# A change to a kernel

A Trainium2 kernel in raw Bass. Each change is traced through the code before it is run; then its result is given, and at the end why.

## The inputs

From the reference program:

~~~python
kernel_name = 'mk_recurrent_d1_jaxref_r4_507147'
_drawn_inputs = setup_inputs
def setup_inputs(seed: int=0):
    np.random.seed(seed)
    _w = jnp.asarray
    def _L0_attn_setup():
        import jax, jax.numpy as jnp
        import numpy as np
        import math
        NUM_RFS = 256
        DIM = 256
        OUT_DIM = 256
        B, S = (4, 512)
        def _rfs(xw, ab, AB, gs):
            dot_products = jnp.einsum('...d,rd->...r', xw, ab[:, None] * gs)
            correction = (0.5 * jnp.sum(xw * xw, axis=-1))[..., None] * (ab * ab)
            return 1.0 / math.sqrt(NUM_RFS) * AB * jnp.exp(dot_products - correction)
        key = jax.random.key(seed)
        k1, k2, k3, k4 = jax.random.split(key, 4)
        x = jax.random.normal(k1, (B, S, DIM), dtype=jnp.float32) * 0.03
        input_weights = jax.random.normal(k2, (OUT_DIM, DIM), dtype=jnp.float32) * 0.03
        xis = jax.random.uniform(k3, (NUM_RFS,), dtype=jnp.float32) * 0.5
        proj_matrix = jax.random.normal(k4, (NUM_RFS, DIM), dtype=jnp.float32)
        return {'x': x, 'input_weights': input_weights, 'xis': xis, 'proj_matrix': proj_matrix}
    _L0_attn_in = _L0_attn_setup()
    def _L0_ffn_setup():
        import jax, jax.numpy as jnp
        import numpy as np
        D_IN, D_HID = (256, 1024)
        def _ternary(key, shape):
            return jax.random.randint(key, shape, -1, 2).astype(jnp.float32)
        def _tlin(x, w, s):
            return jnp.einsum('bsi,oi->bso', x, w) * s
        key = jax.random.key(seed)
        ks = jax.random.split(key, 12)
        inv = lambda fan: 1.0 / np.sqrt(fan).astype(np.float32)
        return {'x': jax.random.normal(ks[0], (4, 512, D_IN), dtype=jnp.float32), 'w1_w': _ternary(ks[1], (D_HID, D_IN)), 'w1_s': jax.random.uniform(ks[2], (D_HID,), dtype=jnp.float32) * inv(D_IN), 'w2_w': _ternary(ks[3], (D_HID, D_IN)), 'w2_s': jax.random.uniform(ks[4], (D_HID,), dtype=jnp.float32) * inv(D_IN), 'h1_w': _ternary(ks[5], (D_HID, D_HID)), 'h1_s': jax.random.uniform(ks[6], (D_HID,), dtype=jnp.float32) * inv(D_HID), 'h2_w': _ternary(ks[7], (D_HID, D_HID)), 'h2_s': jax.random.uniform(ks[8], (D_HID,), dtype=jnp.float32) * inv(D_HID), 'w3_w': _ternary(ks[9], (D_IN, D_HID)), 'w3_s': jax.random.uniform(ks[10], (D_IN,), dtype=jnp.float32) * inv(D_HID)}
    _L0_ffn_in = _L0_ffn_setup()
    _d = {'L0_attn_x': _L0_attn_in['x'], 'L0_attn_input_weights': _L0_attn_in['input_weights'], 'L0_attn_xis': _L0_attn_in['xis'], 'L0_attn_proj_matrix': _L0_attn_in['proj_matrix'], 'L0_ffn_w1_w': _L0_ffn_in['w1_w'], 'L0_ffn_w1_s': _L0_ffn_in['w1_s'], 'L0_ffn_w2_w': _L0_ffn_in['w2_w'], 'L0_ffn_w2_s': _L0_ffn_in['w2_s'], 'L0_ffn_h1_w': _L0_ffn_in['h1_w'], 'L0_ffn_h1_s': _L0_ffn_in['h1_s'], 'L0_ffn_h2_w': _L0_ffn_in['h2_w'], 'L0_ffn_h2_s': _L0_ffn_in['h2_s'], 'L0_ffn_w3_w': _L0_ffn_in['w3_w'], 'L0_ffn_w3_s': _L0_ffn_in['w3_s']}
    _x0 = _d['L0_attn_x']
    _d['L0_attn_x'] = jax.random.normal(jax.random.fold_in(jax.random.key(seed), 1), (8, 1024, 256), dtype=_x0.dtype)
    del _x0
    return _d
def setup_inputs(seed=0):
    import zlib
    import numpy as np
    out = dict(_drawn_inputs(seed))
    spreads = {}
    factors = {}
    for name, (base, spread) in spreads.items():
        noise = np.random.default_rng([zlib.crc32(name.encode()), seed]).standard_normal(out[name].shape)
        drawn = base * np.exp(spread * noise) if base else spread * noise
        out[name] = jnp.asarray(drawn.astype(out[name].dtype))
    for name, factor in factors.items():
        out[name] = (out[name] * factor).astype(out[name].dtype)
    return out
~~~

## The kernel

This version passes the check below. Parts that the changes do not touch are left out, as marked.

~~~python
from contextlib import ExitStack
import concourse.bass as bass
from concourse import mybir
P = 128
D = 256
H = 1024
R = 256
T = 512
NB = T // P
KD = D // P
KH = H // P
Q = KH // 2
RSQRT_SEED = float(0x5F3759DF)
ALU = mybir.AluOpType
ACT = mybir.ActivationFunctionType
F32 = mybir.dt.float32
F32R = mybir.dt.float32r
I32 = mybir.dt.int32
PIECES = ["A11", "A21", "A12", "A22", "S2", "S3", "S4", "S1"]
RING = 8
FLAG_TILE = 7
COUNT = 256
WEIGHTS = 2 * D * H + 2 * H * H + H * D
FAST = [("A11", "b11"), ("A12", "b21"), ("S2", "t2"), ("S1", "t1"), ("S3", "t3"), ("S4", "b22"), ("A22", "t4")]
FAST_ADDS = [False, False, True, False, True, True, True]
SUMS = {"t1": ("b12", "b11"), "t2": ("b22", "t1"), "t3": ("b22", "b12"), "t4": ("b21", "t2")}
class Lane:
    def __init__(self, sem):
        self.sem, self.count, self.todo, self.passed = sem, 0, [], {}
        self.always, self.closing = self.todo, []
    def wait(self, *tokens):
        for sem, value in tokens:
            if self.passed.get(id(sem), 0) < value:
                self.passed[id(sem)] = value
                self.todo.append(lambda e, s=sem, v=value: e.wait_ge(s, v))
    def run(self, make):
        self.todo.append(make)
    def mark(self, make):
        self.count += 1
        self.todo.append(lambda e: make(e).then_inc(self.sem, 1))
        return self.sem, self.count
    def close(self):
        self.todo = self.closing
    def part(self):
        self.todo = []
    def play(self, engine, flag, ready):
        for make in self.always:
            make(engine)
        engine.wait_ge(*ready)
        value = engine.value_load(flag)
        for make in self.closing:
            make(engine)
        with engine.If(value > 0):
            for make in self.todo:
                make(engine)
class Port:
    def __init__(self, sem):
        self.sem, self.count = sem, 0
    def send(self, lane, dst, src, **how):
        self.count += 16
        lane.todo.append(lambda e: e.dma_start(dst, src, **how).then_inc(self.sem, 16))
        return self.sem, self.count
    @property
    def token(self):
        return self.sem, self.count
def build(nc, x, win, proj, cols_in, w3s_in, wT, out):
    NH = x.shape[0] // T
    NT = NH // 2
    with ExitStack() as ctx:
        def sb(name, shape, dt=F32):
            return ctx.enter_context(nc.sbuf_tensor(name, shape, dt))
        def sem(name):
            return ctx.enter_context(nc.semaphore(name))
        w3s = sb("w3s", [P, 2, D])
        cols = sb("cols", [P, 34])
        ident = sb("ident", [P, P])
# ... lines 77 to 87 left out
        amp = sb("amp", [P, 3, KD])
        with ExitStack() as first:
            def sf(name, shape, dt=F32):
                return first.enter_context(nc.sbuf_tensor(name, shape, dt))
            with ExitStack() as before_f:
                early = before_f.enter_context(nc.sbuf_tensor("early", [P, 2 * Q, T], F32))
            F = sf("F", [P, 2 * KD, 2, T], F32R)
# ... lines 95 to 97 left out
            PT = sf("PT", [P, KD, R])
            WS = sf("WS", [P, KD, D])
# ... lines 100 to 115 left out
        ps = ctx.enter_context(nc.psum_tensor("ps", [P, 8, T], F32))
        hs = [nc.dram_tensor(f"hs{layer}", [Q, P, len(PIECES), T], F32).ap() for layer in range(2)]
        q_h = nc.dram_tensor("q_h", [NH, P, NB], F32).ap()
        z_h = nc.dram_tensor("z_h", [2, 4, 32, NB * KD, 4, 32], F32).ap()
        s_h = nc.dram_tensor("s_h", [NH, P, NB, D], F32).ap()
# ... lines 121 to 123 left out
        pe, act, dve, pool = (Lane(sem(n)) for n in ("s_pe", "s_act", "s_dve", "s_pool"))
        sp = Lane(None)
        def port(name):
            return Port(sem(name))
        d_x = [port(f"d_x{j}") for j in range(2)]
        d_res, d_cols, d_pj, d_wi, d_w3s, d_w3 = (port(n) for n in ("d_res", "d_cols", "d_pj", "d_wi", "d_w3s", "d_w3"))
# ... lines 130 to 143 left out
        def scale_col(layer, m):
            return cols[:, 8 * layer + m:8 * layer + m + 1]
        xis = cols[:, 32:34]
        free = [[] for _ in range(8)]
        def cast(dst, src, *tokens, func=ACT.Identity, scale=1.0):
            act.wait(*tokens)
            return act.mark(lambda e: e.activation(dst, src, func, scale=scale))
        def vv(dst, a, b, op, *tokens):
            dve.wait(*tokens)
            return dve.mark(lambda e: e.tensor_tensor(dst, a, b, op))
        def vs(dst, a, s1, s2, op0, op1, *tokens):
            dve.wait(*tokens)
            if op1 is None:
                return dve.mark(lambda e: e.tensor_scalar(dst, a, s1, None, op0))
            return dve.mark(lambda e: e.tensor_scalar(dst, a, s1, s2, op0, op1))
        def vst(dst, a, scalar, b, op0, op1, *tokens):
            dve.wait(*tokens)
            return dve.mark(lambda e: e.scalar_tensor_tensor(out=dst, in0=a, scalar=scalar, in1=b, op0=op0, op1=op1))
        def vcopy(dst, src, *tokens):
            dve.wait(*tokens)
            return dve.mark(lambda e: e.tensor_copy(dst, src))
        def mm(dst, stat, mov, start, stop, loose=False):
            pe.run(lambda e: e.matmul(dst, stat, mov, start=start, stop=stop, skip_group_check=loose))
        def mm_mark(dst, stat, mov, start, stop, loose=False):
            return pe.mark(lambda e: e.matmul(dst, stat, mov, start=start, stop=stop, skip_group_check=loose))
        def group(dst, terms, first=True, last=True, loose=False):
            for n, (stat, mov) in enumerate(terms[:-1]):
                mm(dst, stat, mov, first and n == 0, False, loose)
            stat, mov = terms[-1]
            return mm_mark(dst, stat, mov, first and len(terms) == 1, last, loose)
        def turn(dst, src, blk, n=NB):
            for b in range(n):
                def one(e, b=b):
                    return e.transpose(dst[:, b * P:(b + 1) * P], src[:, b, blk * P:(blk + 1) * P], ident[:, :])
                if b + 1 < n:
                    pe.run(one)
            return pe.mark(one)
        xin_free = [[], []]
        xn_done, norm_done, xT_hi, xT_lo, qrow_done, xT_free, xTf_done, z_stored = {}, {}, {}, {}, {}, {}, {}, {}
        xTf = [v[:, :, :].rearrange("p b d -> p (b d)").rearrange("p (k t) -> p k t", k=KD) for v in xin]
# ... lines 184 to 186 left out
        def load_x(h):
            sp.wait(*xin_free[h % 2])
            return d_x[h % 2].send(sp, xin[h % 2][:, :, :], x_h[h])
        def stats_tasks(halves):
            n0, n1 = 4 * (halves[0] % 2), 4 * (halves[-1] % 2) + 4
            var, y, u, q = (sm[:, i, n0:n1] for i in range(4))
            box = {}
            def means(h, b):
                i = 4 * (h % 2) + b
                if b == 0:
                    dve.wait(d_x[h % 2].token)
                dve.run(lambda e: e.bn_stats(st[:, i, :], xin[h % 2][:, b, :]))
                box["st"] = dve.mark(lambda e: e.bn_stats(st[:, i + 1, :], xin[h % 2][:, b + 1, :]))
            def aggregate():
                dve.wait(box["st"])
                for i in range(n0, n1):
                    box["mv"] = dve.mark(lambda e, i=i: e.bn_aggr(mv[:, i, :], st[:, i, :]))
            def seed():
                a = vs(var, mv[:, n0:n1, 1], 1e-5, None, ALU.add, None, box["mv"])
                a = vs(y.bitcast(I32), var.bitcast(I32), 1, None, ALU.logical_shift_right, None, a)
                box["y"] = vs(y.bitcast(I32), y.bitcast(I32), -1.0, RSQRT_SEED, ALU.mult, ALU.add, a)
            def newton():
                a = vst(u, y, -0.5, y, ALU.mult, ALU.mult, box["y"])
                a = vv(u, u, var, ALU.mult, a)
                box["y"] = vst(y, u, 1.5, y, ALU.add, ALU.mult, a)
            def normalise(h, b):
                j = h % 2
                for c in (b, b + 1):
                    xn_done[h, c] = vs(xin[j][:, c, :], xin[j][:, c, :], mv[:, 4 * j + c, 0:1], sm[:, 1, 4 * j + c:4 * j + c + 1],
                                    ALU.subtract, ALU.mult, box["y"])
            def norms():
                a = vv(q, mv[:, n0:n1, 1], y, ALU.mult, box["y"], *(q_stored[h % 2] for h in halves if q_stored[h % 2]))
                box["q"] = vst(q, q, -0.5 * D, y, ALU.mult, ALU.mult, a)
            out = [lambda h=h, b=b: means(h, b) for h in halves for b in (0, 2)]
            out += [aggregate, seed, newton, newton, newton]
            out += [lambda h=h, b=b: normalise(h, b) for h in halves for b in (0, 2)]
            out += [norms]
            for h in halves:
                norm_done[h] = lambda: box["q"]
            return out
        def turn_rows(h, banks):
            j = h % 2
            pe.wait(*free[banks[0]], *free[banks[1]])
            turned = [None] * KD
            for b in range(NB):
                pe.wait(xn_done[h, b])
                for kd in range(KD):
                    def one(e, b=b, kd=kd):
                        return e.transpose(ps[:, banks[kd], b * P:(b + 1) * P], xin[j][:, b, kd * P:(kd + 1) * P], ident[:, :])
                    turned[kd] = pe.mark(one) if b == NB - 1 else pe.run(one)
            for kd in range(KD):
                hi = cast(xT[j][:, kd, 0, :], ps[:, banks[kd], :], turned[kd], *xT_free.get(h - 2, []))
                xT_lo[h] = vv(xT[j][:, kd, 1, :], ps[:, banks[kd], :], xT[j][:, kd, 0, :].bitcast(F32), ALU.subtract, hi)
            for kd in range(KD):
                xTf_done[h] = vcopy(xTf[j][:, kd, :], ps[:, banks[kd], :], turned[-1])
                free[banks[kd]] = [xTf_done[h]]
        def rows_out(h):
            j = h % 2
            pool.wait(xn_done[h, NB - 1], *([d_zin[j].token] if h - 2 in z_stored else []))
            for c in range(4):
                z_stored[h] = d_zout[j].send(pool, z_h[j][:, :, :, c, :].rearrange("a i n j -> i n a j"),
                                             xin[j][32 * c:32 * c + 32, :, :].rearrange("i b (k a j) -> i (b k) a j", k=KD, a=4))
        def rows_in(h):
            j = h % 2
            pool.wait(z_stored[h], *xT_free[h - 2])
            d_zin[j].send(pool, xT[j][:, :, 1, :].bitcast(F32), z_h[j].rearrange("a i n c j -> (a i) (n c j)").rearrange("p (c t) -> p c t", c=2))
        def turn_blocks(h):
            j = h % 2
            dve.wait(d_zin[j].token)
            for kd in range(KD):
                src = xT[j][:, :, 1, :].bitcast(F32).rearrange("p c (b k n) -> p c b k n", b=2, k=KD)[:, :, :, kd, :]
                dst = xTf[j][:, kd, :].rearrange("p (c b n) -> p c b n", c=2, b=2)
                xTf_done[h] = dve.mark(lambda e, dst=dst, src=src: e.transpose(dst, src))
            xT_hi[h] = cast(xT[j][:, :, 0, :], xTf[j][:, :, :], xTf_done[h], *xT_free[h - 2])
        def split_rows(h):
            j = h % 2
            xT_lo[h] = vv(xT[j][:, :, 1, :], xTf[j][:, :, :], xT[j][:, :, 0, :].bitcast(F32), ALU.subtract, xT_hi[h])
        def norms_out(h):
            sp.wait(norm_done[h]())
            q_stored[h % 2] = d_qout[h % 2].send(sp, q_h[h], sm[:, 3, 4 * (h % 2):4 * (h % 2) + 4])
        def norms_in(h):
            j = h % 2
            sp.wait(q_stored[j], *qrow_free[j])
            qrow_done[h] = d_qin[j].send(sp, qrow[j], q_h[h].rearrange("p b -> (p b)").partition_broadcast(P))
        def w12_ready(m):
            return [d_w12[2 * n + m // Q].token for n in range(2)]
        def gated_step(h, m, pair, dst, *tokens):
            j = h % 2
            pe.wait(xT_lo[h], *w12_ready(m), *free[pair[0]])
            a = group(ps[:, pair[0], :], [(w1[:, k, m * P:(m + 1) * P], xT[j][:, k, g, :]) for k in range(KD) for g in range(2)])
            pe.wait(*free[pair[1]])
            b = group(ps[:, pair[1], :], [(w2[:, k, m * P:(m + 1) * P], xT[j][:, k, g, :]) for k in range(KD) for g in range(2)])
            i = at_stage[0] % 2
            at_stage[0] += 1
            silu = cast(stage[i][:, :], ps[:, pair[0], :], a, *stage_free[i], func=ACT.Silu, scale=scale_col(0, m))
            free[pair[0]] = [silu]
            done = vst(dst, ps[:, pair[1], :], scale_col(1, m), stage[i][:, :], ALU.mult, ALU.mult, b, silu, *tokens)
            free[pair[1]] = [done]
            stage_free[i] = [done]
            return done
        def dots(h, banks, place):
            j = h % 2
            for r in range(KD):
                pe.wait(xTf_done[h], *free[banks[r]])
                tok = group(ps[:, banks[r], :], [(PT[:, kd, r * P:(r + 1) * P], xTf[j][:, kd, :]) for kd in range(KD)])
                i = at_stage[0] % 2
                at_stage[0] += 1
                ex = vst(stage[i][:, :].rearrange("p (b q) -> p b q", b=NB), qrow[j][:, :].rearrange("p (q b) -> p b q", b=NB), ab2[:, r:r + 1],
                         ps[:, banks[r], :].rearrange("p (b q) -> p b q", b=NB), ALU.mult, ALU.add,
                         tok, qrow_done[h], *stage_free[i])
                free[banks[r]] = [ex]
                feat[h] = cast(quad[place][:, KD * j + r, :], stage[i][:, :], ex, *quad_free[place], func=ACT.Exp)
                stage_free[i] = [feat[h]]
            qrow_free[j] = [ex]
            xin_free[j] = [tok]
        f_free, feat, mixed, mix_done = [], {}, {}, {}
        s_free = [[], []]
        yt_free, res_free = [], []
        def mix(h, banks, place):
            j = h % 2
            pe.wait(feat[h], ws_done[0])
            for b in range(NB):
                bank = banks[b // 2]
# ... lines 310 to 319 left out
        def in_rows(v, i):
            return v[:, 2 * i:2 * i + 2, :].rearrange("p a b -> p (a b)")
        ws_done = [None]
# ... lines 323 to 327 left out
        def feed():
# ... lines 329 to 335 left out
            if n < 2 * len(FAST) * Q and p < Q and (layer, name) != (1, "A22"):
# ... lines 337 to 339 left out
                return
            sp.wait(piece_stored[layer, k, name if p < Q else "sums"])
            sp.wait(*ring_free[n % RING])
            fed_by[n] = d_ring[n % RING].send(sp, ring[n % RING][:, :].bitcast(F32), src)
# ... lines 344 to 366 left out
        def high(i, src, g, *tokens):
            return cast(slots[i][:, 2 * g:2 * g + 2, 0, :], src[:, 2 * g:2 * g + 2, :], *tokens, *slot_free[i])
        def low(i, src, g, hi):
            return vv(slots[i][:, 2 * g:2 * g + 2, 1, :], src[:, 2 * g:2 * g + 2, :],
                      slots[i][:, 2 * g:2 * g + 2, 0, :].bitcast(F32), ALU.subtract, hi)
        def pairwise(dst, a, b, op, g, *tokens):
            return vv(dst[:, 2 * g:2 * g + 2, :], a[:, 2 * g:2 * g + 2, :], b[:, 2 * g:2 * g + 2, :], op, *tokens)
        v_ident = pool.mark(lambda e: e.memset(ident[:, :], 0.0))
        v_ones = pool.mark(lambda e: e.memset(ones[:, :], 1.0))
        pool.wait(v_ident)
        c_ident = pool.mark(lambda e: e.affine_select(out=ident[:, :], in_=ident[:, :], compare_op=ALU.not_equal, fill=1.0,
                                                      base=0, pattern=[[-1, P]], channel_multiplier=1))
        pool.mark(lambda e: e.memset(good[:, :], 0.0))
        side = quad[6][:, :, :].rearrange("p a b -> p (a b)")
        pj = side[:, 0:512].rearrange("p (a b) -> p a b", a=KD)
        wi = side[:, 512:1024].rearrange("p (a b) -> p a b", a=KD)
        WF = side[:, 1024:1536].rearrange("p (a b) -> p a b", a=KD)
        qw = side[:, 1536:1792]
        QBw = side[:, 1792:2048].rearrange("p (a b) -> p a b", a=KD)
        load_x(0)
        d_cols.send(sp, cols[:, :], cols_in)
        d_pj.send(sp, pj, proj.rearrange("(a p) d -> p a d", p=P))
        d_wi.send(sp, wi, win.rearrange("(a p) d -> p a d", p=P))
        for half in range(2):
            for n, (name, w) in enumerate((("w1", w1), ("w2", w2))):
                d_w12[2 * n + half].send(pool, w[:, :, half * T:(half + 1) * T], w_kpm[name][:, :, half * T:(half + 1) * T])
        load_x(1)
        d_w3s.send(sp, w3s[:, 0, :], w3s_in)
        d_w3s.send(sp, w3s[:, 1, :], w3s_in)
        def copy_raw(lane, layer, names):
            src = wT[("h1", "h2")[layer]].rearrange("(j k p) (i c) -> j i k p c", j=2, p=P, i=2)
            for name in names:
                p = PIECES.index(name)
                tok = copied[layer, name].send(lane, hs[layer][:, :, p, :], src[p // 2, p % 2])
                for k in range(Q):
                    piece_stored[layer, k, name] = tok
        def factory():
            wide = [v.rearrange("p a b d -> p (a b d)").rearrange("p (n c) -> p n c", n=Q) for v in (s2[:, :, :, :], ry[:, :, :, :])]
            parts = [early[:, 4 * i:4 * i + 4, :] for i in range(2)]
            bufs = wide + [quad[0][:, :, :]] + parts
            use = [0, 1, 2, 4, 3, 1, 4, 3]
            todo = [(layer, k) for layer in range(2) for k in range(Q)]
            landed = {}
            def load(n):
                layer, k = todo[n]
                v = wT[("h1", "h2")[layer]].rearrange("(j k p) (i c) -> k p j i c", j=2, p=P, i=2)[k]
                if stored[use[n]].count:
                    pool.wait(stored[use[n]].token)
                for j in range(2):
                    landed[n] = d_land[use[n]].send(pool, bufs[use[n]][:, 2 * j:2 * j + 2, :], v[:, j, :, :])
            def both(dst, a, b, op):
                pool.wait(pool.mark(lambda e: e.tensor_tensor(dst, a, b, op)))
            def make(n):
                layer, k = todo[n]
                a11, a21, a12, a22 = (bufs[use[n]][:, i, :] for i in range(4))
                pool.wait(landed[n])
                both(a22, a21, a22, ALU.add)
                both(a21, a11, a21, ALU.subtract)
                both(a11, a22, a11, ALU.subtract)
                both(a12, a12, a11, ALU.subtract)
                piece_stored[layer, k, "sums"] = stored[use[n]].send(pool, hs[layer][k][:, Q:2 * Q, :], bufs[use[n]])
            pool.wait(d_w12[0].token, d_w12[2].token)
            for n in range(4):
                load(n)
            for _ in range(RING):
                feed()
            make(0)
            pool.wait(*f_free)
            load(4)
            make(1)
            make(2)
            make(3)
            load(5)
            make(4)
            load(6)
            make(5)
            load(7)
            make(6)
            make(7)
            s_free[0][:] = s_free[1][:] = [stored[0].token]
            quad_free[0] = [stored[2].token]
            f_free[:] = [stored[3].token, stored[4].token]
            yt_free[:] = res_free[:] = [stored[1].token]
        counted_chunks = [0]
        def count_good(some):
# ... lines 452 to 454 left out
            def step(dst, a, b, op):
                pool.wait(pool.mark(lambda e: e.tensor_tensor(dst, a, b, op)))
# ... lines 457 to 460 left out
            for n in range(first, last):
# ... lines 462 to 467 left out
                step(cube[:, :], cube[:, :], v, ALU.subtract)
                pool.wait(pool.mark(lambda e: e.tensor_scalar(cube[:, :], cube[:, :], 0.0, None, ALU.is_equal)))
                step(good[:, :], good[:, :], cube[:, :], ALU.add)
            return pool.sem, pool.count
        counted, counted_odd = [None], [None]
        def count_odd():
            dve.wait(counted[0])
            a = dve.mark(lambda e: e.reduce_sum(odd[:, 0:1], good[:, :], mybir.AxisListType.X))
            counted_odd[0] = vs(odd[:, 1:2], odd[:, 0:1], -1.0, float(WEIGHTS // P), ALU.mult, ALU.add, a)
        def raise_flag(bank):
            pe.wait(counted_odd[0], v_ones, *free[bank])
            tok = mm_mark(ps[0:1, bank, 0:1], odd[:, 1:2], ones[:, :], True, True)
            a = vcopy(flags[0:1, 0:1], ps[0:1, bank, 0:1], tok)
            free[bank] = [a]
            return a
        act.wait(d_cols.token)
        a_ab = act.mark(lambda e: e.activation(amp[:, 0, :], xis, ACT.Exp))
        PAIRS = [((6, 7), (4, 5), (2, 3), (0, 1))[n] for n in (0, 1, 2, 0, 1, 2, 0, 1, 3, 2, 0, 3, 1, 2, 3, 0)]
        PAIRS0 = [((6, 7), (4, 5), (2, 3))[n % 3] for n in range(2 * KH)]
        def gated(t, h, where, side):
            done = {}
            for m in range(KH):
                q = where[m // Q]
                for task in side.get(m, []):
                    task()
                pair = (PAIRS if t else PAIRS0)[KH * (h % 2) + m]
                done[m] = gated_step(h, m, pair, quad[q][:, m % Q, :], *quad_free[q])
            xT_free[h] = [(pe.sem, pe.count)]
            return [done[m] for m in range(Q)], [done[m + Q] for m in range(Q)]
        made_w = {}
        def scale_proj():
            for a in range(KD):
                made_w["pj"] = cast(pj[:, a, :], pj[:, a, :], d_pj.token, d_cols.token, func=ACT.Copy, scale=xis[:, a:a + 1])
        def turn_proj():
            pe.wait(made_w["pj"])
            for kd in range(KD):
                tok = turn(ps[:, 2, kd * R:(kd + 1) * R], pj, kd, KD)
            two = ps[:, 2, :].rearrange("p (a b) -> p a b", a=2)
            made_w["PT"] = cast(PT[:, :, :], two, tok)
            free[2] = [made_w["PT"]]
        wt = quad[5][:, 0, :].rearrange("p (a b) -> p a b", a=KD)
        def turn_win():
            pe.wait(d_wi.token)
            for kd in range(KD):
                tok = turn(ps[:, 3, kd * D:(kd + 1) * D], wi, kd, KD)
            two = ps[:, 3, :].rearrange("p (a b) -> p a b", a=2)
            made_w["wt"] = cast(wt, two, tok)
            free[3] = [made_w["wt"]]
        def norms_win():
            act.wait(d_wi.token)
            for a in range(KD):
                sq = act.mark(lambda e, a=a: e.activation(WF[:, 0, :], wi[:, a, :], ACT.Square, accum_out=ssw[:, a:a + 1]))
                act.wait(sq)
            dve.wait(sq)
            for b in range(KD):
                made_w["qb"] = vs(QBw[:, b, :], ssw[:, b:b + 1].to_broadcast([P, P]), -0.5, None, ALU.mult, None)
            made_w["sq"] = sq
            made_w["a2"] = vv(ab2[:, :], xis, xis, ALU.mult, d_cols.token)
            b1 = vs(amp[:, 1, :], amp[:, 0, :], 1.0 / 16.0, None, ALU.mult, None, a_ab)
            made_w["b2"] = vv(amp[:, 2, :], amp[:, 1, :], amp[:, 1, :], ALU.mult, b1)
        def turn_norms_win():
            pe.wait(made_w["qb"], *free[1])
            tok = turn(ps[:, 1, 0:D], QBw, 0, KD)
            made_w["q"] = vcopy(qw, ps[:, 1, 0:D], tok)
            free[1] = [made_w["q"]]
        def dots_win():
            pe.wait(made_w["PT"], made_w["wt"])
            for r in range(KD):
                tok = group(ps[:, 0, r * D:(r + 1) * D], [(PT[:, kd, r * P:(r + 1) * P], wt[:, kd, :]) for kd in range(KD)])
            quad_free[5] = [tok]
            made_w["dots"] = tok
        def exponents_win():
            for r in range(KD):
                made_w["ex", r] = vst(WF[:, r, :], qw, ab2[:, r:r + 1], ps[:, 0, r * D:(r + 1) * D], ALU.mult, ALU.add,
                                      made_w["dots"], made_w["q"], made_w["a2"], made_w["sq"])
            free[0] = [made_w["ex", r]]
        def features_win():
            for r in range(KD):
                e = cast(WF[:, r, :], WF[:, r, :], made_w["ex", r], func=ACT.Exp)
                f = vs(WS[:, r, :], WF[:, r, :], amp[:, 2, r:r + 1], None, ALU.mult, None, e, made_w["b2"])
                ws_done[0] = f
            quad_free[6] = [ws_done[0]]
        fills = []
        def fill():
            if fills:
                fills.pop(0)()
        class Layer:
            def __init__(self, n, at, made, slot):
                self.n, self.at, self.made, self.slot = n, dict(at, t3=at["b12"], t4=at["t2"]), made, slot
                self.ready = {}
                for name in SUMS:
                    made[name] = [None] * Q
            def subtract(self, name, g):
                p, q = SUMS[name]
                old = quad_free[self.at[name]] if name in ("t1", "t2") else []
                tok = vv(*(quad[self.at[v]][:, 2 * g:2 * g + 2, :] for v in (name, p, q)), ALU.subtract,
                         self.made[p][2 * g + 1], self.made[q][2 * g + 1], *old)
                self.made[name][2 * g] = self.made[name][2 * g + 1] = tok
            def split(self, name, g, i=None):
                if i is None:
                    i = (self.slot + [v for _, v in FAST].index(name)) % 2
                src = quad[self.at[name]]
                hi = high(i, src, g, self.made[name][2 * g + 1])
                self.ready[name] = low(i, src, g, hi)
                if name in ("t3", "b22", "t4") or i == 2:
                    quad_free[self.at[name]] = [self.ready[name]]
# ... lines 574 to 577 left out
            def gelu(name, m, q, tok):
                def one():
                    C.made[name][m] = cast(q[:, m, :], q[:, m, :], tok, func=ACT.Gelu, scale=scale_col(2 + L.n, Q * (name[1] == "2") + m))
                late.append(one)
# ... lines 582 to 621 left out
        ORDER = [("b11", 0, 0), ("b22", 1, 1), ("b12", 1, 0), ("b21", 0, 1)]
        ORDER_END = [("b22", 1, 1), ("b12", 1, 0), ("b11", 0, 0), ("b21", 0, 1)]
        def y_place(h, b):
            if h == 2 * NT - 2:
                return (0, 1, 4, 5)[b], 0
            return 2 * (h % 2) + b // 2, (b % 2) * D
        def down(t, C, between):
# ... lines 629 to 635 left out
            for n, (name, j, kq) in enumerate(order):
                slot = slots[use[name]]
                pe.wait(C.ready[name], d_w3.token)
                last = j in begun
                for b in range(NB):
# ... lines 641 to 654 left out
        def scale_y(h):
            j = h % 2
            sp.wait(*res_free)
            d_res.send(sp, res[:, :, :], x_h[h])
            for i in range(2):
                y_tok[h, i] = vv(in_rows(yt, i), ps[:, 2 * j + i, :], w3s[:, :, :].rearrange("p a b -> p (a b)"), ALU.mult,
                                 y_done[h, 2 * i + 1], d_w3s.token, *yt_free)
                free[2 * j + i] = [y_tok[h, i]]
        def silu_y(h):
            y_tok[h] = cast(yt[:, :, :], yt[:, :, :], y_tok[h, 1], func=ACT.Silu)
        def both_of(h, dst, a, b, op, *tokens):
            if h >= 2 * NT - 2:
                return vv(dst, a, b, op, *tokens)
            pool.wait(*tokens)
            return pool.mark(lambda e: e.tensor_tensor(dst, a, b, op))
        def gate_y(h):
            j = h % 2
            y_tok[h] = both_of(h, yt[:, :, :], yt[:, :, :], s[j][:, :, :], ALU.mult, y_tok[h], mixed[h])
            s_free[j] = [y_tok[h], s_stored[j]]
        def store_y(h):
            c = both_of(h, res[:, :, :], res[:, :, :], yt[:, :, :], ALU.add, y_tok[h], d_res.token)
            yt_free[:] = [c]
            sp.wait(c)
            d_out.send(sp, o_h[h], res[:, :, :])
            res_free[:] = [d_out.token]
        flag_ready = [None]
        pe.wait(c_ident)
        scale_proj()
        turn_proj()
        turn_win()
        for task in stats_tasks([0]):
            task()
        norms_win()
        turn_rows(0, (4, 5))
        dots_win()
        factory()
        for t in range(NT):
            h0, h1 = 2 * t, 2 * t + 1
            at = dict(b11=2, b21=3, b12=4, b22=5, v=1, t1=0, t2=6) if t == 0 else next_at
            L0 = Layer(0, at, {}, 0)
            own = {"b11": at["v"], "b12": at["b11"], "b22": at["t1"], "b21": at["b21"]}
            L1 = Layer(1, dict(own, v=at["t2"], t1=at["b12"], t2=at["b22"]), {n: [None] * Q for n in own}, 1)
            at = L1.at
            own = {"b11": at["v"], "b12": at["b11"], "b22": at["t1"], "b21": at["b21"]}
            C = Layer(2, dict(own, t2=None), {n: [None] * Q for n in own}, 0)
            next_at = dict(b11=at["b12"], b21=at["b22"], b12=at["t2"], b22=own["b11"], v=own["b22"], t1=own["b12"], t2=own["b21"])
            def split(L, name, g, i=None):
                return lambda: L.split(name, g, i)
            def sub(L, name, g):
                return lambda: L.subtract(name, g)
            def next_rows():
                for h in (h0 + 2, h1 + 2) if t + 1 < NT else (h0,):
                    load_x(h)
            rows_go = [lambda: rows_out(h0 + 2)], [lambda: rows_out(h1 + 2), lambda: norms_out(h0 + 2), lambda: norms_out(h1 + 2)]
            todo = stats_tasks([h0 + 2, h1 + 2]) if t + 1 < NT else []
            if t == 0:
                fills += todo
                stats1 = stats_tasks([1])
                side = {m: stats1[2 * m:2 * m + 2] for m in range(KH)}
                side[1].append(turn_norms_win)
                side[2].append(exponents_win)
                norms_out(0)
                side[7] += [lambda: turn_rows(1, (0, 1)), lambda: norms_in(0)]
            else:
                dots(h0, (4, 5), L0.at["v"])
                dots(h1, (2, 3), L0.at["v"])
                next_rows()
                side = {0: [lambda: silu_y(h0 - 1), lambda: gate_y(h0 - 1), lambda: store_y(h0 - 1)],
                        5: [lambda: scale_y(h0 - 2), lambda: silu_y(h0 - 2), lambda: gate_y(h0 - 2), lambda: store_y(h0 - 2)]}
                for m, part in enumerate((todo[:1], todo[1:2], todo[2:3], todo[3:4], todo[4:6], todo[6:7])):
                    side[m + 2] = side.get(m + 2, []) + part
            L0.made["b11"], L0.made["b21"] = gated(t, h0, (L0.at["b11"], L0.at["b21"]), side)
            if t == 0:
                norms_out(1)
            side = {0: [split(L0, "b11", 0)], 1: [split(L0, "b11", 1)]}
            if t == 0:
                side[2], side[3] = [split(L0, "b21", 0)], [split(L0, "b21", 1)]
            if 0 < t < NT - 1:
                for m, part in enumerate((todo[7:8], todo[8:9], todo[9:10], todo[10:11] + rows_go[0], todo[11:12], todo[12:13] + rows_go[1][:1],
                                          todo[13:14] + rows_go[1][1:])):
                    side[m] = side.get(m, []) + part
            elif t:
                fills.append(count_odd)
            L0.made["b12"], L0.made["b22"] = gated(t, h1, (L0.at["b12"], L0.at["b22"]), side)
            if t == 0:
                norms_in(1)
                dots(h0, (4, 5), L0.at["v"])
                features_win()
                dots(h1, (6, 7), L0.at["v"])
            def later(f, h):
                return [lambda: f(h)] if 0 < t < NT - 1 else []
            def norms_away():
                if t == 0:
                    for h in (h0 + 2, h1 + 2):
                        norms_out(h)
                    for h in (h0 + 2, h1 + 2):
                        norms_in(h)
            sums = [sub(L0, n, g) for n in ("t1", "t2") for g in range(2)]
            if t:
                for task in [split(L0, "b21", 0), split(L0, "b21", 1)] + sums[:2]:
                    task()
            mix(h0, (4, 5), L0.at["v"])
            mix(h1, (6, 7), L0.at["v"])
            quad_free[L0.at["v"]] = [mix_done[h0], mix_done[h1]]
            if 0 < t < NT - 1:
                for h in (h0 + 2, h1 + 2):
                    rows_in(h)
                for h in (h0 + 2, h1 + 2):
                    norms_in(h)
            if 0 < t < FLAG_TILE:
                counted[0] = count_good(16)
            product_layer(L0, L1, {
                (0, 0): sums[2:] if t else sums[:2], (0, 1): [] if t else sums[2:], (0, 2): [sub(L0, "t3", 0)], (0, 3): [sub(L0, "t3", 1)],
                (1, 0): [split(L0, "t2", 0)] + ([] if t else [next_rows]), (1, 1): [split(L0, "t2", 1)], (1, 2): [sub(L0, "t4", 0)], (1, 3): [sub(L0, "t4", 1)],
                (2, 0): [split(L0, "t1", 0)], (2, 1): [split(L0, "t1", 1)], (2, 2): [fill, fill] + later(turn_blocks, h0 + 2), (2, 3): [fill, fill] + later(split_rows, h0 + 2),
                (3, 0): [split(L0, "t3", 0)], (3, 1): [split(L0, "t3", 1)],
                (3, 2): [fill, fill] + later(turn_blocks, h1 + 2), (3, 3): [fill, fill] + later(split_rows, h1 + 2),
                (4, 0): [split(L0, "b22", 0)], (4, 1): [split(L0, "b22", 1)],
                (5, 0): [split(L0, "t4", 0)], (5, 1): [split(L0, "t4", 1)], (5, 2): [fill],
# ... lines 774 to 781 left out
                (6, 0): [split(C, "b22", 0, C.slot)], (6, 1): [split(C, "b22", 1, C.slot)], (6, 2): [fill, fill], (6, 3): [fill, fill, fill, fill, norms_away]}
            if t == 0:
                d_w3.send(pool, w3[:, :, :], w_kpm["w3"])
                for w, (layer, name) in enumerate(((1, "A22"), (0, "A11"), (0, "A12"), (0, "A22"), (1, "A11"), (1, "A12"))):
                    jobs[w, 2] = jobs.get((w, 2), []) + [lambda layer=layer, name=name: copy_raw(sp, layer, [name])]
            product_layer(L1, C, jobs)
            quad_free[C.at["b22"]] = [C.ready["b22"]]
            assert not fills
            def between(n):
                if t == FLAG_TILE and n == 0:
                    flag_ready[0] = raise_flag(7)
                if t == 0 and n == 0:
                    turn_rows(h0 + 2, (4, 5))
                if t == 0 and n == 2:
                    turn_rows(h1 + 2, (6, 7))
                if n == 2 and t + 1 < NT:
                    scale_y(h1)
                if n == 1 and t + 1 == NT:
                    scale_y(h1)
                    silu_y(h1)
                    gate_y(h1)
                    store_y(h1)
            down(t, C, between)
        h = 2 * NT - 2
        made_y = {}
        def scaled(b):
            bank, col = y_place(h, b)
            a = vv(yt[:, b, :], ps[:, bank, col:col + D], w3s[:, 0, :], ALU.mult, y_done[h, b], *yt_free)
            made_y[b] = cast(yt[:, b, :], yt[:, b, :], a, func=ACT.Silu)
        def gated_y(b):
            made_y[b] = vv(yt[:, b, :], yt[:, b, :], s[0][:, b, :], ALU.mult, made_y[b], mixed[h])
        def added(b):
            a = vv(xin[0][:, b, :], xin[0][:, b, :], yt[:, b, :], ALU.add, made_y[b], d_x[0].token)
            sp.wait(a)
            d_out.send(sp, o_h[h][:, b, :], xin[0][:, b, :])
        for step, b in ((scaled, 0), (scaled, 1), (gated_y, 0), (added, 0), (scaled, 2), (gated_y, 1), (added, 1), (scaled, 3),
                        (gated_y, 2), (added, 2), (gated_y, 3), (added, 3)):
            step(b)
        sp.close()
        sp.wait(d_out.token)
        lanes = (pe, act, dve, pool)
        ends = [(lane.sem, lane.count) for lane in lanes]
        for lane in (*lanes, sp):
            lane.part()
        sp.wait(*ends, *(v.token for v in stored))
        g_w = port("g_w")
        for dst, name in ((gw1, "w1"), (gw2, "w2"), (gh[0], "h1"), (gh[1], "h2"), (gw3, "w3")):
            for k in range(w_kpm[name].shape[1]):
                g_w.send(sp, dst[:, k, :], w_kpm[name][:, k, :])
        g_x, g_res, g_s, g_out = (port(n) for n in ("g_x", "g_res", "g_s", "g_out"))
        pe.wait(g_w.token)
        free = [[] for _ in range(8)]
        var, y, u = (sm[:, i, 0:NB] for i in range(3))
        last_x, last_out, last_s = [], [], []
        def layer_of(dst, weights, src, done, func, col):
            for m in range(KH):
                bank = 2 + m % 4
                pe.wait(done, *free[bank])
                tok = group(ps[:, bank, :], [(weights[:, k, m * P:(m + 1) * P], src[:, k, :]) for k in range(src.shape[1])])
                a = cast(dst[:, m, :], ps[:, bank, :], tok, func=func, scale=scale_col(col, m))
                free[bank] = [a]
            return a
        for h in range(NH):
# ... lines 845 to 849 left out
            g_s.send(sp, gs[:, :, :], s_h[h])
            dve.wait(g_x.token)
            for b in range(NB):
                a = dve.mark(lambda e, b=b: e.bn_stats(st[:, b, :], gxin[:, b, :]))
# ... lines 854 to 864 left out
            for kd in range(KD):
                pe.wait(a, *free[kd])
                tok = turn(ps[:, kd, :], gxin, kd)
                turned = cast(gxT[:, kd, :], ps[:, kd, :], tok)
                free[kd] = [turned]
            last_x = [tok]
            for m in range(KH):
                ba, bb = 2 + 2 * (m % 2), 3 + 2 * (m % 2)
                pe.wait(turned, *free[ba], *free[bb])
                group(ps[:, ba, :], [(gw1[:, k, m * P:(m + 1) * P], gxT[:, k, :]) for k in range(KD)])
                tok = group(ps[:, bb, :], [(gw2[:, k, m * P:(m + 1) * P], gxT[:, k, :]) for k in range(KD)])
# ... lines 876 to 893 left out
            last_out = [g_out.token]
        sp.wait(g_out.token)
        block = ctx.enter_context(nc.Block())
        flag = flags[0:1, 0:1]
        @block.sync
        def _(e):
            sp.play(e, flag, flag_ready[0])
        @block.gpsimd
        def _(e):
            pool.play(e, flag, flag_ready[0])
        @block.tensor
        def _(e):
            pe.play(e, flag, flag_ready[0])
        @block.scalar
        def _(e):
            act.play(e, flag, flag_ready[0])
        @block.vector
        def _(e):
            dve.play(e, flag, flag_ready[0])
def kernel(**inputs):
# ... lines 914 to 918 left out
    def by_partition(v):
        return v.reshape(-1, P).T
# ... lines 921 to 932 left out
    t = {k: nc.dram_tensor(k, v.shape, mybir.dt.from_np(v.dtype), kind="ExternalInput").ap()
         for k, v in arrays.items()}
    out = nc.dram_tensor("out_0", arrays["in_x"].shape, F32, kind="ExternalOutput").ap()
# ... lines 936 to 940 left out
~~~

## The check

Each version is built for the chip and then run in the instruction-level simulator with its race detector on. The run must end, and the outputs must be finite and agree with the reference within bounds. A version can fail by a data race, a semaphore race, a deadlock, NaN or inf, wrong values, a read of memory that it has not written, or a refusal by the build. The simulator fills memory that was never written with NaN and refuses most reads of bytes that still belong to an earlier tile.

## Change 1, to the kernel above

~~~diff
--- before.py
+++ after.py
@@ -19,6 +19,7 @@
 PIECES = ["A11", "A21", "A12", "A22", "S2", "S3", "S4", "S1"]
 RING = 8
 FLAG_TILE = 7
+WARM = 26
 COUNT = 256
 WEIGHTS = 2 * D * H + 2 * H * H + H * D
 FAST = [("A11", "b11"), ("A12", "b21"), ("S2", "t2"), ("S1", "t1"), ("S3", "t3"), ("S4", "b22"), ("A22", "t4")]
@@ -235,10 +236,12 @@
                         return e.transpose(ps[:, banks[kd], b * P:(b + 1) * P], xin[j][:, b, kd * P:(kd + 1) * P], ident[:, :])
                     turned[kd] = pe.mark(one) if b == NB - 1 else pe.run(one)
             for kd in range(KD):
-                hi = cast(xT[j][:, kd, 0, :], ps[:, banks[kd], :], turned[kd], *xT_free.get(h - 2, []))
+                hi = xT_hi[h] = cast(xT[j][:, kd, 0, :], ps[:, banks[kd], :], turned[kd], *xT_free.get(h - 2, []))
                 xT_lo[h] = vv(xT[j][:, kd, 1, :], ps[:, banks[kd], :], xT[j][:, kd, 0, :].bitcast(F32), ALU.subtract, hi)
+            return lambda: copy_rows(h, banks, turned[-1])
+        def copy_rows(h, banks, tok):
             for kd in range(KD):
-                xTf_done[h] = vcopy(xTf[j][:, kd, :], ps[:, banks[kd], :], turned[-1])
+                xTf_done[h] = vcopy(xTf[h % 2][:, kd, :], ps[:, banks[kd], :], tok)
                 free[banks[kd]] = [xTf_done[h]]
         def rows_out(h):
             j = h % 2
@@ -272,10 +275,19 @@
             return [d_w12[2 * n + m // Q].token for n in range(2)]
         def gated_step(h, m, pair, dst, *tokens):
             j = h % 2
-            pe.wait(xT_lo[h], *w12_ready(m), *free[pair[0]])
-            a = group(ps[:, pair[0], :], [(w1[:, k, m * P:(m + 1) * P], xT[j][:, k, g, :]) for k in range(KD) for g in range(2)])
-            pe.wait(*free[pair[1]])
-            b = group(ps[:, pair[1], :], [(w2[:, k, m * P:(m + 1) * P], xT[j][:, k, g, :]) for k in range(KD) for g in range(2)])
+            pe.wait(xT_hi[h], *w12_ready(m), *free[pair[0]])
+            parts = [[[(w[:, k, m * P:(m + 1) * P], xT[j][:, k, g, :]) for k in range(KD)] for g in range(2)] for w in (w1, w2)]
+            if h == 0 and m == 0:
+                pe.wait(*free[pair[1]])
+                for n in range(2):
+                    group(ps[:, pair[n], :], parts[n][0], True, False, True)
+                pe.wait(xT_lo[h])
+                a, b = (group(ps[:, pair[n], :], parts[n][1], False, True, True) for n in range(2))
+            else:
+                pe.wait(xT_lo[h])
+                a = group(ps[:, pair[0], :], parts[0][0] + parts[0][1])
+                pe.wait(*free[pair[1]])
+                b = group(ps[:, pair[1], :], parts[1][0] + parts[1][1])
             i = at_stage[0] % 2
             at_stage[0] += 1
             silu = cast(stage[i][:, :], ps[:, pair[0], :], a, *stage_free[i], func=ACT.Silu, scale=scale_col(0, m))
@@ -387,12 +399,11 @@
         d_cols.send(sp, cols[:, :], cols_in)
         d_pj.send(sp, pj, proj.rearrange("(a p) d -> p a d", p=P))
         d_wi.send(sp, wi, win.rearrange("(a p) d -> p a d", p=P))
+        sp.wait(d_x[0].token, d_pj.token)
         for half in range(2):
             for n, (name, w) in enumerate((("w1", w1), ("w2", w2))):
                 d_w12[2 * n + half].send(pool, w[:, :, half * T:(half + 1) * T], w_kpm[name][:, :, half * T:(half + 1) * T])
         load_x(1)
-        d_w3s.send(sp, w3s[:, 0, :], w3s_in)
-        d_w3s.send(sp, w3s[:, 1, :], w3s_in)
         def copy_raw(lane, layer, names):
             src = wT[("h1", "h2")[layer]].rearrange("(j k p) (i c) -> j i k p c", j=2, p=P, i=2)
             for name in names:
@@ -510,8 +521,9 @@
             pe.wait(d_wi.token)
             for kd in range(KD):
                 tok = turn(ps[:, 3, kd * D:(kd + 1) * D], wi, kd, KD)
-            two = ps[:, 3, :].rearrange("p (a b) -> p a b", a=2)
-            made_w["wt"] = cast(wt, two, tok)
+            made_w["turned"] = tok
+        def copy_win():
+            made_w["wt"] = cast(wt, ps[:, 3, :].rearrange("p (a b) -> p a b", a=2), made_w["turned"])
             free[3] = [made_w["wt"]]
         def norms_win():
             act.wait(d_wi.token)
@@ -544,8 +556,7 @@
         def features_win():
             for r in range(KD):
                 e = cast(WF[:, r, :], WF[:, r, :], made_w["ex", r], func=ACT.Exp)
-                f = vs(WS[:, r, :], WF[:, r, :], amp[:, 2, r:r + 1], None, ALU.mult, None, e, made_w["b2"])
-                ws_done[0] = f
+                ws_done[0] = cast(WS[:, r, :], WF[:, r, :], e, made_w["b2"], func=ACT.Copy, scale=amp[:, 2, r:r + 1])
             quad_free[6] = [ws_done[0]]
         fills = []
         def fill():
@@ -679,14 +690,14 @@
             res_free[:] = [d_out.token]
         flag_ready = [None]
         pe.wait(c_ident)
+        for _ in range(WARM):
+            mm(ps[:, 1, 0:P], ident[:, :], ident[:, :], True, True)
         scale_proj()
         turn_proj()
         turn_win()
         for task in stats_tasks([0]):
             task()
-        norms_win()
-        turn_rows(0, (4, 5))
-        dots_win()
+        copy_first = turn_rows(0, (0, 1))
         factory()
         for t in range(NT):
             h0, h1 = 2 * t, 2 * t + 1
@@ -710,11 +721,17 @@
             if t == 0:
                 fills += todo
                 stats1 = stats_tasks([1])
-                side = {m: stats1[2 * m:2 * m + 2] for m in range(KH)}
-                side[1].append(turn_norms_win)
-                side[2].append(exponents_win)
+                side = {m: stats1[3 * m:3 * m + 3] for m in range(KH)}
+                side[0].append(copy_win)
+                side[1] += [norms_win, copy_first, dots_win]
+                side[2].append(turn_norms_win)
+                side[3].append(exponents_win)
                 norms_out(0)
-                side[7] += [lambda: turn_rows(1, (0, 1)), lambda: norms_in(0)]
+                d_w3s.send(sp, w3s[:, 0, :], w3s_in)
+                d_w3s.send(sp, w3s[:, 1, :], w3s_in)
+                copies1 = []
+                side[5] += [lambda: copies1.append(turn_rows(1, (0, 1))), lambda: norms_in(0)]
+                side[6].append(lambda: copies1[0]())
             else:
                 dots(h0, (4, 5), L0.at["v"])
                 dots(h1, (2, 3), L0.at["v"])
@@ -738,8 +755,8 @@
             L0.made["b12"], L0.made["b22"] = gated(t, h1, (L0.at["b12"], L0.at["b22"]), side)
             if t == 0:
                 norms_in(1)
+                features_win()
                 dots(h0, (4, 5), L0.at["v"])
-                features_win()
                 dots(h1, (6, 7), L0.at["v"])
             def later(f, h):
                 return [lambda: f(h)] if 0 < t < NT - 1 else []
@@ -791,9 +808,9 @@
                 if t == FLAG_TILE and n == 0:
                     flag_ready[0] = raise_flag(7)
                 if t == 0 and n == 0:
-                    turn_rows(h0 + 2, (4, 5))
+                    turn_rows(h0 + 2, (4, 5))()
                 if t == 0 and n == 2:
-                    turn_rows(h1 + 2, (6, 7))
+                    turn_rows(h1 + 2, (6, 7))()
                 if n == 2 and t + 1 < NT:
                     scale_y(h1)
                 if n == 1 and t + 1 == NT:
~~~

### Trace

1. Hunks in order.
 - `WARM = 26`: a new constant.
 - `turn_rows`: records `xT_hi[h]`. The two `vcopy` reads of its banks move into `copy_rows`, returned as a lambda.
 - `gated_step`: waits `xT_hi[h]`. For h=0, m=0 it splits the groups into high parts and low parts, with `loose` set.
 - Loads: an SP wait on `d_x[0]` and `d_pj`. The `d_w3s` sends leave this place.
 - `turn_win`: the ACT copy of bank 3 moves into `copy_win`.
 - `features_win`: the DVE multiply into `WS` becomes an ACT Copy scaled by `amp`.
 - Prologue: 26 matmuls into `ps[:, 1, 0:P]`. `turn_rows(0, ...)` moves from banks (4, 5) to (0, 1). `norms_win` and `dots_win` leave.
 - First tile: the tasks are spread again over `side`, and `d_w3s` is sent after `norms_out(0)`.
 - After `gated`: `features_win` goes before both `dots`.
 - `between`: the returned copies are called at once for h=2 and h=3.

2. Does every h have `xT_hi` when `gated_step` reads it? Halves 0 to 3 go through `turn_rows`, which now sets it; later halves get it from `turn_blocks`. The token kept is the kd=1 cast, and ACT marks count in order on a strict FIFO engine, so kd=0 is covered as well. Closed by `hi = xT_hi[h] = cast(...)`.

3. Split groups at h=0, m=0. The pair is (6, 7). For bank 6, `group(..., parts[0][0], True, False, True)` issues k=0 with start true and k=1 with start false, stop false. Bank 7 does the same. Then `parts[n][1]` with `first=False` adds two more terms and stops. Each open group has its own bank, so no start clears the other's bits. The generator unpacks a as bank 6's final token and b as bank 7's. `pe.wait(xT_lo[h])` stands before the low terms, and the sum is the same four products. This place is sound.

4. SP wait and `d_w3s`. `d_x[0].token` is 16 and `d_pj.token` is 16; both sends precede the wait on SP, and neither needs a later SP instruction. The w1 and w2 loads are on `pool`, so the wait delays only what SP sends next. `d_w3s` still reaches 32 through two sends, issued after `norm_done[0]`, which `stats_tasks([0])` has put on DVE. `scale_y` reads `d_w3s.token` later in the build, so it waits for 32. No cycle appears.

5. Warm matmuls. They read `ident` after `pe.wait(c_ident)`, with the result in bank 1, columns 0 to 127, 512 bytes per partition. The next writer of bank 1 is PE again, in `turn_rows(0, (0, 1))`. The Trainium skill's PSUM page states that matmuls start and complete in program order, so these writes land before the transposes. Nobody reads the warm values. Legal.

6. `copy_win` and bank 3. `turn_win` writes bank 3 without a following copy; the next user is `PAIRS0[2]`, which is (2, 3), at m=2. `side[0]` emits `copy_win` before m=0, so `free[3]` is set when m=2 waits. The destination `wt` is in `quad[5]`, which h=0 does not write, as its `where` is (2, 3). Closed by `free[3] = [made_w["wt"]]`.

7. Task counts. `stats_tasks([1])` gives 2 means, aggregate, seed, 3 newton, 2 normalise, norms: 10 entries. Slices of three give m=0: 0 to 2, m=1: 3 to 5, m=2: 6 to 8, m=3: 9. `turn_rows(1, ...)` at m=5 needs `xn_done[1, 3]`, set at m=2. `norms_in(0)` follows `norms_out(0)`. `copies1[0]` is filled at m=5 and called at m=6. All names exist in time.

8. Bank 0 for h=0. The writers and readers are now: PE transposes (kd=0), the ACT cast for the high part, the DVE subtract for the low part, and the deferred `vcopy(xTf[h % 2][:, kd, :], ps[:, banks[kd], :], tok)` with `banks[0]` equal to 0. The question: does `dots_win`, which writes `ps[:, 0, r * D:(r + 1) * D]`, wait for that last read?
 The printed function begins `pe.wait(made_w["PT"], made_w["wt"])`. It has no `*free[0]`. Both tokens are ACT marks: the `PT` cast of bank 2 and the `copy_win` cast of bank 3.

9. Could an earlier PE wait order it indirectly? Before `dots_win`, PE has waited in `gated_step` m=0 on `xT_hi[0]`, the weights and `xT_lo[0]`. That covers the high cast and the subtract of bank 0. It does not cover `copy_first`, emitted on DVE only in `side[1]`, after m=0's `vst`. The DVE count of `xT_lo[0]` is lower than that of the copies. ACT's `wt` cast waits on `made_w["turned"]`, a PE token, and it is placed before m=0's silu, so it carries no later DVE progress either. `copy_rows` does set `free[0] = [xTf_done[0]]`, but only `turn_norms_win` reads such a list among these helpers, and that is `free[1]`.

10. Schedule by hand. PE: m=0 low terms of banks 6 and 7, then `dots_win` into bank 0 as soon as `PT` and `wt` are there, both of which are early. DVE: the stats tasks of `side[0]`, m=0's `vst`, which waits for b and silu, then seed and two newtons, then `norms_win`'s wait on `sq` and its small ops, and only then the bank 0 copy. Thus the PE write tends to precede the DVE read of the same columns 0 to 511, and nothing orders them. The PSUM page calls for guarding by bank and quadrant; engines are independent without a semaphore. The copied `xTf[0]` could hold dot products in place of the turned rows, a corruption behind the same race.

11. Remaining places. `turn_norms_win` at m=2 waits `*free[1]`, now the h=0 copy, so bank 1 is ordered. `exponents_win` at m=3 waits `dots`, `q`, `a2`, `sq`, and sets `free[0]`; `turn_rows(1, (0, 1))` waits on both banks' lists. `features_win` on ACT waits e and `made_w["b2"]` before reading `WF` and `amp`, and an ACT scale column is used in `scale_proj` too. `mix` waits `ws_done[0]` for `WS`. These hold. The left-out lines of `product_layer` and `mix` come after the place in step 8.

12. Weighing. One fault stands: the unguarded PE write of bank 0 in `dots_win` against DVE's `copy_first` read. It lies in the first tile, with no order on any schedule, so the race detector should meet it before the values are compared. The forecast is a data race in PSUM bank 0.

Verdict before the run: it fails with a data race (chance of passing: 4 in 100).

### Result

The version failed with a data race.

~~~text
PsumBankConflict: PSUM bank conflict (core 0): DVE READ(ps) and the earlier PE WRITE(ps) both use PSUM bank 0, partitions 0-31, and nothing orders them: the earlier instruction is PE instruction #54 and engine DVE is only synchronized with PE instructions through #50.
Prior Instruction I-2721 :  PE Matmult out=[dt.float32@ps_set+256:[[4096, 128], [1, 256]]] in=[dt.float32@quad5_set+256:[[2048, 128], [1, 256]], dt.float32@PT_set+384:[[512, 128], [1, 128]]] start_tensor_calc=False stop_tensor_calc=True tile_size=(128, 128) tile_position=(0, 0)  update:S[s_pe]++1
Current Instruction I-16366 : DVE TensorCopy out=[dt.float32@xin0_set:[[1024, 128], [1, 512]]] in=[dt.float32@ps_set:[[4096, 128], [1, 512]]]  update:S[s_dve]++1
~~~

## Trying a fix

Steps 8 and 9 found this fault. The message's Matmult I-2721, PE #54, is `dots_win`'s last product into bank 0; TensorCopy I-16366 is `copy_first` reading that bank into `xin0`, synchronized only through #50. PE must wait for that copy, through `free[0]`.

~~~diff
--- before.py
+++ after.py
@@ -544,5 +544,5 @@
             free[1] = [made_w["q"]]
         def dots_win():
-            pe.wait(made_w["PT"], made_w["wt"])
+            pe.wait(made_w["PT"], made_w["wt"], *free[0])
             for r in range(KD):
                 tok = group(ps[:, 0, r * D:(r + 1) * D], [(PT[:, kd, r * P:(r + 1) * P], wt[:, kd, :]) for kd in range(KD)])
~~~

`side[1]` calls `copy_first` before `dots_win`, so `free[0]` already holds the bank 0 copy's DVE token when the wait is built. DVE reaches that copy after m=0's products and `norms_win`'s squares, none of which needs `dots_win`, so no cycle arises. Bank 1 already waits on `free[1]`. The remaining risk is a second race that this one hid, perhaps in left-out lines. Chance of passing: 88 in 100.

The patched version passed the check.

The run confirms that the added `*free[0]` closes the reported race and that no second fault shows in the check; the patched version was not run on a chip. It cures the fault with no more order than needed, and keeps the whole change. It gives up the overlap of `dots_win`, and the PE work queued behind it, with the copy of bank 0. No hunk was tested alone.

## Why change 1 failed

The deciding rule, from the Trainium skill's PSUM page, is that two engines' accesses to one bank and quadrant need an order, reads included. Before the change `turn_rows` used banks 4 and 5 there, so `dots_win` had no copy of bank 0 to wait for. A chip would be harmed too (not run): the copy could take dot products into `xTf[0]`, or collide, which the page says raises an error and returns wrong data.

The trace in hindsight. Steps 8 to 10 decided it: the missing `*free[0]`, the absence of an indirect order, and PE reaching bank 0 before DVE's copy. The failing run does not test the later places in step 11 by itself, but the patched version differs only in the added wait, so the check accepted the split groups, the warm matmuls and the ACT-made `WS` together with it. The verdict rested on no left-out line.

To carry over. When a PSUM read is deferred or its tile is moved to another bank, list every later access by another engine to the quadrants that the read uses in its bank, and check that each is ordered after that read, by a wait for its token or through other waits; here a helper that had been the bank's first user had no such order.
